# A change to a kernel

A Trainium2 kernel in raw Bass. Each change is traced through the code before it is run; then its result is given, and at the end why.

## The inputs

From the reference program:

~~~python
kernel_name = 'mk_perceiver_d2_seqx_r2_9aad09'
~~~

The reference program's inputs, by name, type and shape:

~~~text
x: float32 [16, 64, 512]
ctx_512: float32 [16, 1601, 256]
L0_xattn_Wq: float32 [512, 512]
L0_xattn_bq: float32 [512]
L0_xattn_Wk: float32 [256, 512]
L0_xattn_bk: float32 [512]
L0_xattn_Wv: float32 [256, 512]
L0_xattn_bv: float32 [512]
L0_xattn_Wo: float32 [512, 512]
L0_xattn_bo: float32 [512]
L0_attn_W_logA: float32 [16, 1, 32]
L0_attn_b_logA: float32 [16, 1]
L0_attn_W_XBC: float32 [16, 160, 32]
L0_attn_b_XBC: float32 [16, 160]
L0_attn_W_gate: float32 [16, 32, 32]
L0_attn_b_gate: float32 [16, 32]
L0_attn_W_out: float32 [512, 512]
L0_attn_b_out: float32 [512]
L0_ffn_router_w: float32 [16, 512]
L0_ffn_router_b: float32 [16]
L0_ffn_w1: float32 [2048, 512]
L0_ffn_b1: float32 [2048]
L0_ffn_w2: float32 [512, 2048]
L0_ffn_b2: float32 [512]
L1_xattn_Wq: float32 [512, 512]
L1_xattn_bq: float32 [512]
L1_xattn_Wk: float32 [256, 512]
L1_xattn_bk: float32 [512]
L1_xattn_Wv: float32 [256, 512]
L1_xattn_bv: float32 [512]
L1_attn_Wq: float32 [512, 64]
L1_attn_Wk: float32 [512, 64]
L1_attn_Wv: float32 [512, 512]
L1_ffn_w_gate: float32 [1536, 512]
L1_ffn_w_up: float32 [1536, 512]
L1_ffn_w_down: float32 [512, 1536]
~~~

## The kernel

This version passes the check below. Parts that the changes do not touch are left out, as marked.

~~~python
from contextlib import ExitStack
import numpy as np
import concourse.bass as bass
from concourse import mybir
F32 = mybir.dt.float32
BF16 = mybir.dt.bfloat16
I16 = mybir.dt.int16
U16 = mybir.dt.uint16
ALU = mybir.AluOpType
ACT = mybir.ActivationFunctionType
AX = mybir.AxisListType.X
P = 128
B, L, D = 16, 64, 512
TOK = B * L
NT = TOK // P
# ... lines 16 to 24 left out
QW = 401
# ... lines 26 to 30 left out
ROWS = P // NROW
WKW = (2 * NROW - 1) * ROWS
# ... lines 33 to 38 stand in the diff
QMAX = 32767.0
class Kit:
# ... lines 41 to 47 stand in the diff
        self.w2 = nc.dram_tensor("ffn_w2_parts", (P, 2, NB, D), BF16, kind="Internal").ap()
        self.queries = nc.dram_tensor("q_rows", (B, P // 4, 4 * 2 * KD * L), BF16, kind="Internal").ap()
        self.scratch = {n: nc.dram_tensor(f"parts_{n}", (P, 2, WCOLS), BF16, kind="Internal").ap()
                        for n in Dequant.MATRICES}
    def sb(self, ctx, name, shape, dt=F32):
        return ctx.enter_context(self.nc.sbuf_tensor(name, shape, dt))
    def ps(self, ctx, name, shape, dt=F32):
        return ctx.enter_context(self.nc.psum_tensor(name, shape, dt))
# ... lines 56 to 68 stand in the diff
            pe.matmul(bank[:, 0:2 * P], pattern[:, 0:P], pattern, start=True, stop=True)
    def clear_semaphores(self):
# ... lines 71 to 73 left out
class Norm:
    def __init__(self, k, ctx, name, x, ident, banks, xT, loaded=None, xhat=None, split=None, home=None):
# ... lines 76 to 86 stand in the diff
            self.rstd = home[:, 8 * NT:9 * NT].rearrange("p (t n) -> p t n", t=NT)
            self.small = home[:, 9 * NT:13 * NT].rearrange("p (a t) -> p a t", a=4)
        self.xhat = k.sb(ctx, name + "_xhat", [P, NT, D]) if xhat is None else xhat
        self.s_stats = k.sem(ctx, name + "_stats_done")
        self.s_var = k.sem(ctx, name + "_var_done")
        self.s_root = k.sem(ctx, name + "_root_done")
        self.s_hat = k.sem(ctx, name + "_xhat_done")
# ... lines 94 to 109 stand in the diff
        ve, root, r, u = (self.small[:, n, :] for n in range(4))
        dve.tensor_scalar(ve, self.meanvar[:, :, 1], EPS, None, ALU.add).then_inc(self.s_var, 1)
        dve.wait_ge(self.s_root, 1)
        dve.reciprocal(r, root).then_inc(self.s_var, 1)
        dve.wait_ge(self.s_var, 2)
        dve.tensor_tensor(u, r, r, ALU.mult).then_inc(self.s_var, 1)
        dve.wait_ge(self.s_var, 3)
        dve.tensor_tensor(u, u, ve, ALU.mult).then_inc(self.s_var, 1)
        dve.wait_ge(self.s_var, 4)
        dve.tensor_scalar(u, u, -0.5, 1.5, ALU.mult, ALU.add).then_inc(self.s_var, 1)
        dve.wait_ge(self.s_var, 5)
        dve.tensor_tensor(self.rstd[:, :, 0], r, u, ALU.mult).then_inc(self.s_var, 1)
        dve.wait_ge(self.s_var, 6)
    def hat_on_vector(self, dve, tiles):
        for t in tiles:
            dve.tensor_scalar(self.xhat[:, t, :], self.x[:, t, :], self.meanvar[:, t, 0:1],
                              self.rstd[:, t, :], ALU.subtract, ALU.mult).then_inc(self.s_hat, 1)
# ... lines 127 to 129 left out
    def turn_on_tensor(self, pe, t, ready=None):
# ... lines 131 to 133 left out
        for j in range(KD):
            last = pe.transpose(self.banks[t % len(self.banks)][:, j * P:(j + 1) * P],
                                self.xhat[:, t, j * P:(j + 1) * P], self.ident[:])
        last.then_inc(self.s_turned, 1)
    def on_scalar(self, nc, act):
        self.root_on_scalar(nc, act)
# ... lines 140 to 145 stand in the diff
        act.wait_ge(self.s_turned, t + 1)
        for dst in (self.xT,) if self.split is None else (self.xT, self.split[0]):
# ... lines 148 to 156 left out
class SharedNorm(Norm):
    HALF = NT // 2
    BY_SCALAR = (2, 4, 6)
# ... lines 160 to 167 stand in the diff
        eng.wait_ge(self.s_xT, sum(t < tiles for t in self.BY_SCALAR))
        eng.wait_ge(self.s_xT_dve, sum(t < tiles for t in self.BY_VECTOR))
    def turn_on_tensor(self, pe, t):
# ... lines 171 to 176 left out
        for j in range(KD):
            last = pe.transpose(self.banks[t % len(self.banks)][:, j * P:(j + 1) * P],
# ... lines 179 to 187 stand in the diff
            act.wait_ge(self.s_turned, t + 1)
# ... lines 189 to 198 stand in the diff
                            self.banks[t % len(self.banks)][:].rearrange("p (j n) -> p j n", j=KD)).then_inc(self.s_xT_dve, 1)
PROJ = []
# ... lines 201 to 205 left out
NPROJ = len(PROJ)
# ... lines 207 to 216 left out
def batch_plan(b):
    slots = []
    for p in range(NPAIR if b < B else 4):
        steps = [("proj", n) for n in range(*SLICES[p])] if b < B - 1 else []
        if b == B - 1:
            steps.append(("tile", p - 1) if p else ("bias", 0))
        if 2 <= NPAIR * b + p < NPAIR * B + 2:
# ... lines 224 to 226 left out
        if b == B and p == 3:
# ... lines 228 to 230 left out
PLANS = [batch_plan(b) for b in range(B + 1)]
RING_BASE = [NPROJ]
for _plan in PLANS:
    RING_BASE.append(RING_BASE[-1] + sum(1 for s in _plan for e in s if e[0] != "pv"))
def ring_events(b, p):
    g = RING_BASE[b] + sum(1 for s in PLANS[b][:p] for e in s if e[0] != "pv")
    groups = 0
    for e in PLANS[b][p]:
        if e[0] == "pv":
            yield e, None, False
        else:
            yield e, g, groups == EXP_AFTER and b < B
# ... lines 243 to 246 left out
def cross0_batches(k, ident, tri, low, qT, wk, wv, bk, catT, bvT, wo):
    nc, d = k.nc, k.d
    with ExitStack() as ctx:
# ... lines 250 to 261 left out
        last = kT[:, 0].rearrange("p s m n -> p (s m n)").bitcast(F32)
# ... lines 263 to 270 left out
        home_x = k.x
# ... lines 272 to 286 left out
        scores = score[:].rearrange("p (c n) -> p c n", c=4)[:, :, 0:QW]
        ring = [k.ps(ctx, f"x0_ring{n}", [P, 512]) for n in range(RING)]
        pv = k.ps(ctx, "x0_pv", [P, 512])
        s_x = [k.sem(ctx, f"q0_x_in{n}") for n in range(2)]
# ... lines 291 to 303 left out
        norm = Norm(k, ctx, "q0", x, ident, quarter[0:2], xT, lambda t: (s_x[t // 4], 16), xhat=x, home=norm_home)
# ... lines 305 to 310 stand in the diff
        set_ph = k.sem(ctx, "x0_prob_pad_set")
# ... lines 312 to 315 left out
        ring_free = k.sem(ctx, "x0_ring_free")
# ... lines 317 to 331 left out
        x_done = k.sem(ctx, "o0_x_done")
        block = ctx.enter_context(nc.Block())
        ctxT = d["ctxT"].rearrange("b (j p) n -> p b j n", p=P)
        PAIRS = NPAIR * B
        LAST = PAIRS - NPAIR
        OUTS = [next(g for e, g, _ in ring_events(b + 1, 2) if e[0] == "out") for b in range(B)]
        OUT = OUTS[B - 2]
        BIAS = next(g for e, g, _ in ring_events(B - 1, 0) if e[0] == "bias")
# ... lines 340 to 342 left out
        def _(sp):
            def load_chunk(b, c, ready):
                if b >= B:
# ... lines 346 to 350 left out
            def load_queries(b, free):
                if b >= B:
# ... lines 353 to 359 left out
            for n in range(2):
                sp.dma_start(x[:, 4 * n:4 * n + 4, :], xv[:, 4 * n:4 * n + 4, :]).then_inc(s_x[n], 16)
# ... lines 362 to 426 left out
        def _(pool):
# ... lines 428 to 496 left out
        def _(pe):
# ... lines 498 to 622 left out
        def _(act):
            def project_hi(n, par, g):
                kind, c, m = PROJ[n]
                act.wait_ge(ring_full, g + 1)
                if kind == "K":
                    n0, w = QW * c, QUARTERS[c][1]
                    nc.scalar.activation(kT[:, par, 0, m, n0:n0 + w], ring[g % RING][:, 0:w], ACT.Identity,
                                         bias=bk[:, KD * turned(c) + m:KD * turned(c) + m + 1]).then_inc(hi_done, 1)
# ... lines 631 to 634 left out
            def exps(g):
# ... lines 636 to 638 left out
                nc.scalar.activation(prob[:, g % 2, :].rearrange("p (c n) -> p c n", n=QW), scores, ACT.Exp,
                                     bias=nmax[:, g % 2:g % 2 + 1],
# ... lines 641 to 652 left out
            for b, plan in enumerate(PLANS):
                for p in range(len(plan)):
# ... lines 655 to 657 left out
                    for e, g, vector in ring_events(b, p):
# ... lines 659 to 668 left out
                        if e[0] == "out":
                            act.wait_ge(hi_done, g)
                            act.wait_ge(ring_full, g + 1)
                            nc.scalar.copy(shares_of[e[1] == B - 1], ring[g % RING][:, 4 * L:8 * L]).then_inc(hi_done, 1)
                            continue
                        if vector or e[0] in ("tile", "bias"):
# ... lines 675 to 680 left out
        def _(dve):
# ... lines 682 to 685 left out
            def project_hi(n, par, g):
                kind, c, m = PROJ[n]
                dve.wait_ge(ring_full, g + 1)
                if kind == "K":
                    n0, w = QW * c, QUARTERS[c][1]
                    dve.tensor_scalar(kT[:, par, 0, m, n0:n0 + w], ring[g % RING][:, 0:w],
                                      bk[:, KD * turned(c) + m:KD * turned(c) + m + 1], None, ALU.add).then_inc(hi_done, 1)
# ... lines 693 to 696 left out
            def project_lo(n, par, g):
                kind, c, m = PROJ[n]
                dve.wait_ge(hi_done, g + 1)
                if kind == "K":
                    n0, w = QW * c, QUARTERS[c][1]
                    dve.scalar_tensor_tensor(
                        kT[:, par, 1, m, n0:n0 + w], ring[g % RING][:, 0:w],
                        bk[:, KD * turned(c) + m:KD * turned(c) + m + 1],
                        kT[:, par, 0, m, n0:n0 + w], ALU.add, ALU.subtract).then_inc(ring_free, 1)
                else:
                    kw = PTILES[m][1]
                    dve.tensor_tensor(v[0:kw, par, m, :, 1, :],
                                      ring[g % RING][0:kw, :].rearrange("p (h d) -> p h d", h=H),
                                      v[0:kw, par, m, :, 0, :], ALU.subtract).then_inc(ring_free, 1)
# ... lines 711 to 713 left out
            def residual(t):
                dve.wait_ge(x_in[t >= X_EARLY], 16 * (X_EARLY if t < X_EARLY else NT - X_EARLY))
                if t < NT - 1:
                    dve.wait_ge(ring_free, next(g for e, g, _ in ring_events(B - 1, t + 1) if e[0] == "tile") + 1)
# ... lines 718 to 724 stand in the diff
                dve.wait_ge(pv_done, g + 1)
                dve.tensor_reduce(sums_of[g >= LAST][:, g % NPAIR, :], pv[:, 0:2 * L].rearrange("p (s q) -> p q s", s=2), AX,
                                  ALU.add).then_inc(sum_done, 1)
# ... lines 728 to 737 left out
            dve.tensor_tensor(fold[:], half[:, :, 0, :], half[:, :, 1, :], ALU.add).then_inc(fold_set, 1)
# ... lines 739 to 746 left out
            for n, (m, c) in enumerate(qgroups):
                dve.wait_ge(s_q, n + 1)
                dve.tensor_scalar(qf[:, n % 2, :], quarter[2 + n % 2], bq[:, m:m + 1], float(DH) ** -0.5,
                                  ALU.add, ALU.mult).then_inc(s_qf, 1)
# ... lines 751 to 763 left out
            for b, plan in enumerate(PLANS):
                for p in range(len(plan)):
                    pair = NPAIR * b + p
                    if b < B:
                        dve.wait_ge(s_done, pair + 1)
                        dve.tensor_reduce(nmax[:, pair % 2:pair % 2 + 1], scores, mybir.AxisListType.XY, ALU.max,
# ... lines 770 to 772 left out
                    if b == B and p == 0:
                        low_of_last()
                    if b == B and p < 3:
                        for t in ((0, 1, 2), (3,), (4,))[p]:
                            residual(t)
                    for e, g, vector in ring_events(b, p):
# ... lines 779 to 782 left out
                        elif e[0] == "out":
                            dve.wait_ge(hi_done, g + 1)
                            dve.tensor_tensor(catT[:, :, L * e[1]:L * e[1] + L],
                                              ring[g % RING][:, 0:4 * L].rearrange("p (n q) -> p n q", n=4),
                                              shares_of[e[1] == B - 1].rearrange("p (n q) -> p n q", n=4), ALU.mult).then_inc(ring_free, 1)
                        elif e[0] in ("tile", "bias"):
                            t = e[1]
                            if e[0] == "bias":
# ... lines 791 to 796 stand in the diff
                                to, to_add = bo, bo
                            for n, done in ((0, hi_done), (D // 2, ring_free)):
                                w = slice(n, n + D // 2)
                                dve.tensor_tensor(to[:, w], ring[g % RING][:, w], to_add[:, w], ALU.add).then_inc(done, 1)
                    if b < B:
                        inverse(pair)
# ... lines 803 to 809 stand in the diff
XA = P + 4
SETS = (6, 0, 2)
def state_space(k, ident, tri, x):
    nc, d = k.nc, k.d
    with ExitStack() as ctx:
# ... lines 815 to 860 left out
        s_x = k.sem(ctx, "m_x_full")
# ... lines 862 to 874 left out
        s_yg = k.sem(ctx, "m_yg_done")
# ... lines 876 to 881 stand in the diff
        steps = [(w, g, c) for w in range(2) for g in range(KD) for c in range(2)]
# ... lines 883 to 888 left out
        def _(pool):
# ... lines 890 to 893 left out
            for i in range(16):
# ... lines 895 to 898 left out
                pool.tensor_tensor(fw_parts[:, u, 0], fw[:, u], zero[:].broadcast_to([P, 1024]), ALU.add).then_inc(s_fhi, 1)
# ... lines 900 to 902 left out
        def _(sp):
# ... lines 904 to 930 left out
            for i in range(16):
                for h, done in ((0, s_fhi), (1, s_flo)):
                    sp.wait_ge(done, i + 1)
# ... lines 934 to 944 left out
        def _(pe):
# ... lines 946 to 1036 left out
        def _(act):
# ... lines 1038 to 1060 left out
        def _(dve):
            norm.on_vector(dve)
            dve.wait_ge(s_w, 16 * 6)
            for t in range(NT):
                dve.wait_ge(s_x, t + 1)
                if t >= 2:
                    dve.wait_ge(s_xn, t - 1)
                dve.tensor_tensor(xb[:, t % 2, :].rearrange("p (b g n) -> p b g n", b=2, g=2), projected(t)[:, :, :, 0:P],
                                  bX[:].rearrange("p (b g n) -> p b g n", b=2, g=2), ALU.add).then_inc(s_xb, 1)
                dve.tensor_tensor(la[:, t, :].rearrange("p (b g n) -> p b g n", b=2, g=2), projected(t)[:, :, :, P:XA],
                                  bA[:].rearrange("p (b g n) -> p b g n", b=2, g=2), ALU.add).then_inc(s_la, 1)
# ... lines 1072 to 1076 left out
            dve.tensor_scalar(barred[:], tri[:].unsqueeze(1).broadcast_to([P, 4, P]), -BARRED, BARRED,
                              ALU.mult, ALU.add).then_inc(s_bar, 1)
            dve.wait_ge(s_c, 1)
            for n in range(2):
# ... lines 1081 to 1091 left out
                dve.tensor_scalar(minus3[part_rows, c], cum3[part_rows, c], -1.0, None, ALU.mult).then_inc(s_cumT, 1)
            dve.wait_ge(s_b, 16 * 5)
            for n in range(2 * KD):
                dve.wait_ge(s_g, n + 1)
                dve.tensor_scalar(gT[:, n // 2, 512 * (n % 2):512 * (n % 2) + 512], banks[4 + n % 2],
                                  bG[:, n // 2:n // 2 + 1], None, ALU.add).then_inc(s_gT, 1)
            def gated(n):
                t, g = units[n]
                dve.wait_ge(s_y, n + 1)
                dve.tensor_tensor(yg[:, g, t * P:(t + 1) * P], banks[6 + n % 2][:, 0:P],
                                  gT[:, g, t * P:(t + 1) * P], ALU.mult).then_inc(s_yg, 1)
            def mixed(n):
# ... lines 1104 to 1107 left out
                for r in range(2):
                    last = dve.tensor_tensor(mix[:, n % 2, r::2, :], dec[:, n % 2, r::2, :],
                                             banks[2 + 2 * (n % 2) + r][:, 0:2 * P].rearrange("p (a i) -> p a i", a=2),
                                             ALU.mult)
                last.then_inc(s_mix, 1)
            for n, (t, g) in enumerate(units):
# ... lines 1114 to 1116 left out
                if 4 <= n < 4 + NT:
                    dve.tensor_tensor(x[:, n - 4, :], x[:, n - 4, :], bO[:], ALU.add).then_inc(s_xo, 1)
# ... lines 1119 to 1128 stand in the diff
TOPK = NB // 4
MASKED = 3
def block_ffn(k, ident, x, wqk, bqk):
    nc, d = k.nc, k.d
    with ExitStack() as ctx:
        h = k.sb(ctx, "f_h", [P, 2, NB, TOK], BF16)
        early = h[:, 0].rearrange("p a n -> p (a n)").bitcast(F32)
        xhat = early[:, 0:NT * D].rearrange("p (t n) -> p t n", t=NT)
# ... lines 1137 to 1175 left out
        s_hhi = k.sem(ctx, "f_h_hi_done")
        s_hlo = k.sem(ctx, "f_h_lo_done")
# ... lines 1178 to 1183 stand in the diff
        norm = Norm(k, ctx, "f", x, ident, banks[0:2], xT, xhat=xhat, split=(xs[:, 0], xs[:, 1]))
        block = ctx.enter_context(nc.Block())
# ... lines 1186 to 1192 left out
        def _(sp):
# ... lines 1194 to 1210 left out
        def _(pool):
            pool.memset(lower[:], 1.0).then_inc(s_set, 1)
            pool.wait_ge(s_set, 1)
            pool.affine_select(out=lower[:], in_=lower[:], compare_op=ALU.is_ge, fill=0.0, base=-1,
# ... lines 1215 to 1222 left out
        def _(pe):
# ... lines 1224 to 1306 left out
        def _(act):
# ... lines 1308 to 1316 left out
            for n, (blk, c) in enumerate(groups):
# ... lines 1318 to 1320 left out
                nc.scalar.activation(masked[:, n % MASKED, :], hidden_banks[n % 6][:], ACT.Relu,
                                     bias=b1[:, blk:blk + 1]).then_inc(s_masked, 1)
# ... lines 1323 to 1336 left out
        def _(dve):
# ... lines 1338 to 1346 left out
            def softmax(c):
# ... lines 1348 to 1360 left out
                dve.tensor_tensor(p, p, wide(s[:, 2]), ALU.mult).then_inc(s_v[c], 1)
# ... lines 1362 to 1366 left out
            def below(c):
                dve.wait_ge(s_v[c], 7)
                dve.tensor_tensor(beats[:, 1], beats[:, 0], lower[:].unsqueeze(1).broadcast_to([P, 4, NB, NB]),
                                  ALU.mult).then_inc(s_v[c], 1)
            def beaten(c):
                dve.wait_ge(s_v[c], 8)
                dve.tensor_reduce(rank[:, 0, tiles(c), :], beats[:, 1], AX, ALU.add).then_inc(s_v[c], 1)
            def beating(c):
                dve.wait_ge(s_v[c], 8)
                dve.tensor_reduce(rank[:, 1, tiles(c), :], beats[:, 1].rearrange("p t i j -> p t j i"), AX,
                                  ALU.add).then_inc(s_v[c], 1)
            def masked_of(c):
# ... lines 1379 to 1383 left out
                dve.scalar_tensor_tensor(mask[:, tiles(c), :], rank[:, 2, tiles(c), :], float(NB - 1 - TOPK),
                                         order[:].broadcast_to([P, 4, NB]), ALU.add, ALU.is_lt).then_inc(s_v[c], 1)
            def turned_mask(c):
                dve.wait_ge(s_mtt, c + 1)
                dve.tensor_scalar(maskT[:, 512 * c:512 * c + 512], banks[c][0:NB, :], -1.0, OFF,
                                  ALU.add, ALU.mult).then_inc(s_mtc, 1)
# ... lines 1390 to 1402 left out
            for n in range(len(groups)):
                if n == SECOND:
                    turned_mask(1)
                if n >= NB and n - NB < NT:
                    dve.tensor_tensor(x[:, n - NB, :], x[:, n - NB, :], b2[:], ALU.add).then_inc(s_xo, 1)
# ... lines 1408 to 1412 left out
            for t in range(NT):
                for slot in range(len(groups) + 3 * t, len(groups) + 3 * t + 3):
                    for i in dq.fronts(slot):
# ... lines 1416 to 1424 stand in the diff
        qk = k.sb(ctx, "y_qk", [P, NT, KC, P])
# ... lines 1426 to 1432 left out
def cross1_queries(k, ident, x, wqk, bqk, qk, cq, cT, cT_in, cn, cn_in):
    nc, d = k.nc, k.d
    with ExitStack() as ctx:
# ... lines 1436 to 1446 left out
        s_x = k.sem(ctx, "yq_x_done")
        norm = SharedNorm(k, ctx, "yq", x, ident, banks[0:2] + banks[4:8], xT)
# ... lines 1449 to 1451 left out
        def _(sp):
# ... lines 1453 to 1461 left out
        def _(pe):
# ... lines 1463 to 1481 left out
        def _(act):
            norm.on_scalar(nc, act)
        @block.vector
        def _(dve):
            def keyed_out(n):
                m, c = kgroups[n]
                dve.wait_ge(s_k, n + 1)
                dve.tensor_scalar(qk[:, 4 * c:4 * c + 4, m, :], keyed[n][:].rearrange("p (t q) -> p t q", q=P),
                                  bqk[:, m:m + 1], None, ALU.add).then_inc(s_qk, 1)
# ... lines 1491 to 1493 left out
            def value_bias(t):
                dve.tensor_tensor(x[:, t, :], x[:, t, :], bv[:], ALU.add).then_inc(s_x, 1)
# ... lines 1496 to 1508 left out
            dve.tensor_scalar(cq[:], banks[6][:, 0:NT], bqk[:, KC:KC + 1], None, ALU.add).then_inc(s_x, 1)
def cross1_batches(k, ident, x, qk, cq, cT, cT_in, cn, cn_in):
    nc, d = k.nc, k.d
    with ExitStack() as ctx:
# ... lines 1513 to 1531 left out
        s_pv = k.sem(ctx, "y_pv_full")
# ... lines 1533 to 1538 stand in the diff
        ctxN = d["ctx"].rearrange("b p n -> p b n")
        @block.sync
        def _(sp):
            def load(u, par, ready):
                sp.wait_ge(s_s, ready)
                sp.dma_start(qs[:, par], qk[:, bass.ds(u, 1)].rearrange("p a j q -> p (a j) q")).then_inc(qs_in[par], 16)
                for s in range(2):
                    src = ctxT[:, bass.ds(2 * u + s, 1)].rearrange("p a j n -> p (a j) n")
                    sp.dma_start(cT[:, par, s], src).then_inc(cT_in[par], 16)
                sp.wait_ge(s_pv, ready)
                for s in range(2):
                    src = ctxN[:, bass.ds(2 * u + s, 1)].rearrange("p a n -> p (a n)")
# ... lines 1551 to 1564 left out
        def _(pe):
            def tile(u, par, scores, products):
                if scores:
# ... lines 1568 to 1582 left out
                if products:
# ... lines 1584 to 1619 left out
                    if not (isinstance(u, int) and u == 1):
                        pe.wait_ge(s_x, u - 1)
# ... lines 1622 to 1626 left out
        def _(act):
            def tile(u, par, scores, products):
# ... lines 1629 to 1637 left out
                if scores:
                    act.wait_ge(s_m, 3 * u + 3)
                    nc.scalar.activation(prob[:, par, :], score[:, 0:NK], ACT.Exp, bias=stat[:, par, 2:3],
# ... lines 1641 to 1648 left out
        def _(dve):
            def tile(u, par, scores, products):
                if scores:
                    dve.wait_ge(s_s, u + 1)
                    dve.tensor_reduce(stat[:, par, 0:1], score[:, 0:NK], AX, ALU.max).then_inc(s_m, 1)
                    dve.wait_ge(s_m, 3 * u + 1)
                    share = cq[:, u:u + 1] if isinstance(u, int) else cq[:, bass.ds(u, 1)]
# ... lines 1656 to 1661 stand in the diff
                    dve.reciprocal(rinv[:], stat[:, other, 3:4]).then_inc(s_inv, 1)
                    dve.wait_ge(s_inv, u)
                    dve.wait_ge(s_pv, u)
                    dve.tensor_scalar(o[:], pv[:, 0:CD], rinv[:], None, ALU.mult).then_inc(s_o, 1)
                    dve.wait_ge(s_wo, u)
                    if isinstance(u, int):
                        xt = x[:, u - 1, :]
# ... lines 1669 to 1675 stand in the diff
    nc, d = k.nc, k.d
    with ExitStack() as ctx:
# ... lines 1678 to 1696 left out
        s_e = k.sem(ctx, "s_exp_done")
        s_t = k.sem(ctx, "s_turned")
# ... lines 1699 to 1704 stand in the diff
        block = ctx.enter_context(nc.Block())
        @block.sync
        def _(sp):
# ... lines 1708 to 1715 left out
        def _(pe):
# ... lines 1717 to 1729 left out
            def scores(c):
# ... lines 1731 to 1741 left out
            def outputs(t):
                pe.wait_ge(s_vc, t + 1)
                pe.wait_ge(s_tc, t // HALF + 1)
                if t >= 2:
                    pe.wait_ge(s_x, t - 1)
# ... lines 1747 to 1776 left out
        def _(act):
# ... lines 1778 to 1780 left out
            def exps(c):
                act.wait_ge(s_b, c + 1)
                for t in range(HALF * c, HALF * c + HALF):
                    nc.scalar.activation(prob[:, t, :], sc[:, t, :], ACT.Exp, bias=stat[:, 1, t:t + 1],
# ... lines 1785 to 1793 left out
        def _(dve):
# ... lines 1795 to 1799 left out
            for c in range(2):
                part = slice(HALF * c, HALF * c + HALF)
                dve.wait_ge(s_s, c + 1)
                dve.tensor_tensor(sc[:, part, :], banks[4 + c][:].rearrange("p (t n) -> p t n", t=HALF),
                                  low[:].unsqueeze(1).broadcast_to([P, HALF, P]), ALU.add).then_inc(s_sc, 1)
# ... lines 1805 to 1807 left out
                dve.tensor_scalar(stat[:, 1, part], stat[:, 0, part], -float(DQ) ** -0.5, None, ALU.mult).then_inc(s_b, 1)
# ... lines 1809 to 1811 left out
                                banks[6 + c][:].rearrange("p (t q) -> p t q", q=P)).then_inc(s_tc, 1)
            dve.wait_ge(s_e, NT)
# ... lines 1814 to 1823 stand in the diff
WCOLS = NF * D // P
class Dequant:
# ... lines 1826 to 1829 left out
    def __init__(self, k, ctx, stage):
# ... lines 1831 to 1843 left out
        self.s_out = [k.sem(ctx, f"w_out{n}") for n in range(self.PARTS)]
# ... lines 1845 to 1862 left out
    def on_sync(self, sp, between, other_loads):
# ... lines 1864 to 1868 left out
        def turn(i):
            u = i % self.PARTS
            if i >= self.PARTS:
                sp.wait_ge(self.s_out[u], 16 * (i // self.PARTS))
            for h, done in ((0, self.s_hi), (1, self.s_lo)):
                sp.wait_ge(done, i + 1)
# ... lines 1875 to 1891 left out
        for n in range(self.PARTS):
            sp.wait_ge(self.s_out[n], 16 * (self.count // self.PARTS))
    def front_on_vector(self, dve, i):
# ... lines 1895 to 1900 left out
        dve.tensor_scalar(s, s, 1.0 / 7.0, 1e-12, ALU.mult, ALU.max).then_inc(self.s_unit, 1)
# ... lines 1902 to 1904 left out
        dve.tensor_tensor(blocks, blocks, inv.unsqueeze(2).broadcast_to([P, 512 // QB, QB]),
                          ALU.mult).then_inc(self.s_unit, 1)
        dve.wait_ge(self.s_unit, 5 * i + 4)
        dve.tensor_scalar(w, w, ROUND, ROUND + 7.0, ALU.add, ALU.min).then_inc(self.s_unit, 1)
        dve.wait_ge(self.s_unit, 5 * i + 5)
        dve.scalar_tensor_tensor(blocks, blocks, ROUND, s.unsqueeze(2).broadcast_to([P, 512 // QB, QB]),
                                 ALU.subtract, ALU.mult).then_inc(self.s_back, 1)
# ... lines 1912 to 1920 left out
def quant_ffn(k, ident, x, wug, wd, s_w):
    nc, d = k.nc, k.d
    with ExitStack() as ctx:
# ... lines 1924 to 1926 left out
        xhat = early[:, 0:NT * D].rearrange("p (t n) -> p t n", t=NT)
# ... lines 1928 to 1935 left out
        amax = k.sb(ctx, "g_amax", [P, 5, 2 * MF])
# ... lines 1937 to 1946 stand in the diff
        s_all = k.sem(ctx, "g_peak_all")
# ... lines 1948 to 1966 left out
        s_x = k.sem(ctx, "g_x_done")
        s_st = k.sem(ctx, "g_stored")
        norm = Norm(k, ctx, "g", x, ident, banks, None, xhat=xhat)
# ... lines 1970 to 1978 left out
        def _(sp):
            out = k.out.rearrange("(t p) n -> p t n", p=P)
            for t in range(NT):
                sp.wait_ge(s_x, t + 1)
# ... lines 1983 to 1985 left out
        def _(pool):
            pool.memset(big[:], ROUND).then_inc(s_big, 1)
            pool.wait_ge(s_peak, 1)
            pool.partition_all_reduce(peak[:, 0, 1:2], peak[:, 0, 0:1], P, bass.bass_isa.ReduceOp.max).then_inc(s_all, 1)
        @block.tensor
        def _(pe):
# ... lines 1992 to 2022 left out
            for n, (m, at) in enumerate(HALVES):
                pe.wait_ge(s_ol, n + 1)
                for t in range(at.start // P, at.stop // P):
# ... lines 2026 to 2028 left out
                    if m == MF - 1:
# ... lines 2030 to 2040 stand in the diff
            for t in range(NT):
                act.wait_ge(norm.s_turned, t + 1)
                nc.scalar.activation(uT[:, :, t * P:(t + 1) * P], banks[t][:].rearrange("p (j n) -> p j n", j=KD),
                                     ACT.Identity, bias=big[:], scale=unit[:, 0, 1:2]).then_inc(norm.s_xT, 1)
# ... lines 2045 to 2049 left out
            def rounded(dst, src, n, done):
                nc.scalar.activation(dst, src, ACT.Identity, bias=big[:], scale=unit[:, n, 1:2]).then_inc(done, 1)
# ... lines 2052 to 2085 left out
        def _(dve):
# ... lines 2087 to 2091 left out
                dve.wait_ge(s_all, n + 1)
            def unit_of(n, count):
# ... lines 2094 to 2103 stand in the diff
                part = slice(NT // 2 * n, NT // 2 * n + NT // 2)
                dve.tensor_reduce(amax[:, 0, part], xhat[:, part, :], AX, ALU.max,
# ... lines 2106 to 2129 left out
            def chain(c):
                if 2 <= c <= MF + 1:
                    i = c - 2
                    dve.wait_ge(s_sg, i + 1)
                    dve.tensor_scalar(tmp[:, i % NB_T, :], tmp[:, i % NB_T, :], 65535.0 / 65536.0, ROUND / 65536.0,
                                      ALU.min, ALU.add).then_inc(s_s2, 1)
                    dve.wait_ge(s_s2, i + 1)
                    dve.tensor_tensor(gate[:, i, :], fraction[:, i % NB_T, :], whole[1][:, i, :],
                                      ALU.mult).then_inc(s_gs, 1)
# ... lines 2139 to 2155 left out
            dve.tensor_scalar(unit[:, 2, 2:3], peak[:, 2, 1:2], unit[:, 1, 0:1], 2.0 ** -16 / QMAX,
                              ALU.mult, ALU.mult).then_inc(s_unit, 1)
# ... lines 2158 to 2162 left out
            dve.tensor_scalar(unit[:, 2, 1:2], unit[:, 2, 3:4], unit[:, 1, 0:1], 2.0 ** -16,
                              ALU.mult, ALU.mult).then_inc(s_unit, 1)
# ... lines 2165 to 2167 left out
            dve.tensor_tensor(unit[:, 3, 2:3], unit[:, 2, 0:1], unit[:, 3, 0:1], ALU.mult).then_inc(s_unit, 1)
            dve.wait_ge(s_unit, 11)
            dve.tensor_scalar(unit[:, 3, 3:4], unit[:, 3, 2:3], 1.0 / QMAX, None, ALU.mult).then_inc(s_unit, 1)
# ... lines 2171 to 2173 left out
            for m in range(MF):
                dve.wait_ge(s_h1, m + 1)
                dve.wait_ge(s_u1, m + 1)
                dve.tensor_tensor(gate[:, m, :], whole[1][:, m, :], whole[0][:, m, :], ALU.mult).then_inc(s_h2, 1)
# ... lines 2178 to 2183 left out
            dve.tensor_scalar(unit[:, 4, 0:1], peak[:, 4, 1:2], unit[:, 3, 3:4], 1e-12, ALU.mult,
# ... lines 2185 to 2188 left out
            dve.tensor_tensor(unit[:, 4, 1:2], unit[:, 4, 2:3], unit[:, 3, 2:3], ALU.mult).then_inc(s_unit, 1)
# ... lines 2190 to 2195 left out
            for t in range(NT):
                dve.wait_ge(s_y, t + 1)
                dve.scalar_tensor_tensor(x[:, t, :], banks[t][:], unit[:, 4, 0:1], x[:, t, :], ALU.mult,
                                         ALU.add).then_inc(s_x, 1)
def cross0(k, ident, tri, low, x):
    d = k.d
    with ExitStack() as c0:
        catT = k.sb(c0, "catT", [P, 4, TOK])
        bvT = k.sb(c0, "bvT", [P, 4])
        qT = x[:].rearrange("p t n -> p (t n)").bitcast(BF16).rearrange("p (b h m q) -> p b h m q", b=B, h=2, m=KD)
# ... lines 2206 to 2210 left out
def build(nc, d, out):
    k = Kit(nc, d, out)
    with ExitStack() as ctx:
        ident = k.sb(ctx, "ident", [P, P])
        tri = k.sb(ctx, "tri", [P, P])
        low = k.sb(ctx, "low", [P, P])
# ... lines 2217 to 2222 stand in the diff
            wqk = k.sb(both, "wqk", [P, KD, CD + 1])
# ... lines 2224 to 2232 left out
def load_small(k, pairs):
    nc = k.nc
    with ExitStack() as ctx:
# ... lines 2236 to 2238 left out
        def _(sp):
# ... lines 2240 to 2259 left out
    ctx = i["ctx_512"]
# ... lines 2261 to 2304 left out
~~~

## The check

Each version is built for the chip and then run in the instruction-level simulator with its race detector on. The run must end, and the outputs must be finite and agree with the reference within bounds. A version can fail by a data race, a semaphore race, a deadlock, NaN or inf, wrong values, a read of memory that it has not written, or a refusal by the build. The simulator fills memory that was never written with NaN and refuses most reads of bytes that still belong to an earlier tile.

## Change 1, to the kernel above

~~~diff
--- before.py
+++ after.py
@@ -33,6 +33,8 @@
 def turned(c):
     return c * NROW // 4
 EPS = 1e-5
+ROOT_SEED = 1597463007.0
+I32 = mybir.dt.int32
 ROUND = 12582912.0
 BARRED = 1e38
 FAR = -3.0e38
@@ -41,7 +43,7 @@
     def __init__(self, nc, d, out):
         self.nc, self.d, self.out = nc, d, out
         self.used = []
-        self.stats = None
+        self.stats = self.meanvar = self.rstd = self.shift = None
         self.x = None
         self.picks = nc.dram_tensor("head_picks", (P, H * P), BF16, kind="Internal").ap()
         self.w1 = nc.dram_tensor("ffn_w1_parts", (4, P, 2, KD, 512), BF16, kind="Internal").ap()
@@ -56,13 +58,37 @@
     def sem(self, ctx, name):
         self.used.append(self.nc.alloc_semaphore(name=name))
         return self.used[-1]
-    def tile_stats(self, dve, x, t, done):
+    def tile_stats(self, dve, x, t, done, counted):
         dve.wait_ge(*done)
         if isinstance(t, int):
-            dve.bn_stats(self.stats[:, t, :], x[:, t, :])
+            dve.bn_stats(self.stats[:, t, :], x[:, t, :]).then_inc(counted, 1)
         else:
             dve.bn_stats(self.stats[:, bass.ds(t, 1), :].rearrange("p a n -> p (a n)"),
-                         x[:, bass.ds(t, 1), :].rearrange("p a n -> p (a n)"))
+                         x[:, bass.ds(t, 1), :].rearrange("p a n -> p (a n)")).then_inc(counted, 1)
+    def norm_scales(self, dve, first, last, step, base):
+        ve, r, u = self.meanvar[:, first:last, 1], self.rstd[:, first:last, 0], self.shift[:, first:last]
+        if base:
+            dve.wait_ge(step, base)
+        for t in range(first, last):
+            dve.bn_aggr(self.meanvar[:, t, :], self.stats[:, t, :]).then_inc(step, 1)
+        done = base + last - first
+        dve.wait_ge(step, done)
+        dve.tensor_scalar(ve, ve, EPS, None, ALU.add).then_inc(step, 1)
+        dve.wait_ge(step, done + 1)
+        dve.tensor_scalar(r.bitcast(I32), ve.bitcast(I32), 1, None, ALU.logical_shift_right).then_inc(step, 1)
+        dve.wait_ge(step, done + 2)
+        dve.tensor_scalar(r.bitcast(I32), r.bitcast(I32), -1.0, ROOT_SEED, ALU.mult, ALU.add).then_inc(step, 1)
+        done += 3
+        for _ in range(3):
+            dve.wait_ge(step, done)
+            dve.scalar_tensor_tensor(u, r, -0.5, r, ALU.mult, ALU.mult).then_inc(step, 1)
+            dve.wait_ge(step, done + 1)
+            dve.tensor_tensor(u, u, ve, ALU.mult).then_inc(step, 1)
+            dve.wait_ge(step, done + 2)
+            dve.scalar_tensor_tensor(r, u, 1.5, r, ALU.add, ALU.mult).then_inc(step, 1)
+            done += 3
+        dve.wait_ge(step, done)
+        dve.scalar_tensor_tensor(u, self.meanvar[:, first:last, 0], -1.0, r, ALU.mult, ALU.mult).then_inc(step, 1)
     def keep_busy(self, pe, ident, bank, count):
         pattern = ident[:].bitcast(BF16)
         for _ in range(count):
@@ -76,11 +102,9 @@
         self.split = split
         self.x, self.ident, self.banks, self.xT = x, ident, banks, xT
         self.loaded = loaded
+        self.k = k
         if home is None:
-            self.stats = k.sb(ctx, name + "_stats", [P, NT, 6]) if loaded else k.stats
-            self.meanvar = k.sb(ctx, name + "_meanvar", [P, NT, 2])
-            self.rstd = k.sb(ctx, name + "_rstd", [P, NT, 1])
-            self.small = k.sb(ctx, name + "_small", [P, 4, NT])
+            self.meanvar, self.rstd = k.meanvar, k.rstd
         else:
             self.stats = home[:, 0:6 * NT].rearrange("p (t n) -> p t n", t=NT)
             self.meanvar = home[:, 6 * NT:8 * NT].rearrange("p (t n) -> p t n", t=NT)
@@ -94,16 +118,24 @@
         self.s_low = k.sem(ctx, name + "_low_done")
         self.s_turned = k.sem(ctx, name + "_turned")
         self.s_xT = k.sem(ctx, name + "_xT_done")
+    LAST_SCALES = 14
     def on_vector(self, dve):
-        self.small_on_vector(dve)
-        self.hat_on_vector(dve, range(NT))
+        if self.loaded:
+            self.small_on_vector(dve)
+            self.hat_on_vector(dve, range(NT))
+        else:
+            self.hat_on_vector(dve, range(NT // 2))
+            self.last_scales_on_vector(dve)
+            self.hat_on_vector(dve, range(NT // 2, NT))
+    def last_scales_on_vector(self, dve):
+        self.k.norm_scales(dve, NT - 1, NT, self.s_var, 0)
+        dve.wait_ge(self.s_var, self.LAST_SCALES)
     def small_on_vector(self, dve):
-        before = NT if self.loaded else 0
-        if self.loaded:
-            for t in range(NT):
-                dve.wait_ge(*self.loaded(t))
-                dve.bn_stats(self.stats[:, t, :], self.x[:, t, :]).then_inc(self.s_stats, 1)
-            dve.wait_ge(self.s_stats, before)
+        before = NT
+        for t in range(NT):
+            dve.wait_ge(*self.loaded(t))
+            dve.bn_stats(self.stats[:, t, :], self.x[:, t, :]).then_inc(self.s_stats, 1)
+        dve.wait_ge(self.s_stats, before)
         for t in range(NT):
             dve.bn_aggr(self.meanvar[:, t, :], self.stats[:, t, :]).then_inc(self.s_stats, 1)
         dve.wait_ge(self.s_stats, before + NT)
@@ -140,6 +172,8 @@
         for t in range(NT):
             self.turned_on_scalar(nc, act, t)
     def root_on_scalar(self, nc, act):
+        if not self.loaded:
+            return
         act.wait_ge(self.s_var, 1)
         nc.scalar.activation(self.small[:, 1, :], self.small[:, 0, :], ACT.Sqrt).then_inc(self.s_root, 1)
     def turned_on_scalar(self, nc, act, t):
@@ -160,8 +194,7 @@
     BY_VECTOR = (0, 1, 3, 5, 7)
     def __init__(self, k, ctx, name, x, ident, banks, xT):
         super().__init__(k, ctx, name, x, ident, banks, xT)
-        self.shift = k.sb(ctx, name + "_shift", [P, NT])
-        self.s_shift = k.sem(ctx, name + "_shift_done")
+        self.shift = k.shift
         self.s_hat_act = k.sem(ctx, name + "_xhat_scalar_done")
         self.s_xT_dve = k.sem(ctx, name + "_xT_vector_done")
     def wait_turned(self, eng, tiles):
@@ -179,9 +212,9 @@
                                 self.xhat[:, t, j * P:(j + 1) * P], self.ident[:])
         last.then_inc(self.s_turned, 1)
     def on_scalar(self, nc, act):
-        self.root_on_scalar(nc, act)
-        act.wait_ge(self.s_shift, 1)
         for t in range(self.HALF, NT):
+            if t == NT - 1:
+                act.wait_ge(self.s_var, self.LAST_SCALES)
             nc.scalar.activation(self.xhat[:, t, :], self.x[:, t, :], ACT.Identity, bias=self.shift[:, t:t + 1],
                                  scale=self.rstd[:, t, :]).then_inc(self.s_hat_act, 1)
         for t in self.BY_SCALAR:
@@ -189,10 +222,8 @@
             nc.scalar.copy(self.xT[:, :, t * P:(t + 1) * P],
                            self.banks[t % len(self.banks)][:].rearrange("p (j n) -> p j n", j=KD)).then_inc(self.s_xT, 1)
     def on_vector(self, dve):
-        self.small_on_vector(dve)
-        dve.scalar_tensor_tensor(self.shift[:], self.meanvar[:, :, 0], -1.0, self.rstd[:, :, 0], ALU.mult,
-                                 ALU.mult).then_inc(self.s_shift, 1)
         self.hat_on_vector(dve, range(self.HALF))
+        self.last_scales_on_vector(dve)
         for t in self.BY_VECTOR:
             dve.wait_ge(self.s_turned, t + 1)
             dve.tensor_copy(self.xT[:, :, t * P:(t + 1) * P],
@@ -305,6 +336,7 @@
         qgroups = [(m, c) for m in range(KD) for c in range(TOK // 512)]
         ctx_in = [k.sem(ctx, f"x0_ctx_in{n}") for n in range(2)]
         spilled = k.sem(ctx, "x0_q_spilled")
+        stats_done = k.sem(ctx, "x0_tiles_counted")
         qp_in = [k.sem(ctx, f"x0_qp_in{n}") for n in range(2)]
         set_done = k.sem(ctx, "x0_set")
         set_pad = k.sem(ctx, "x0_pad_set")
@@ -718,7 +750,7 @@
                 dve.tensor_tensor(home_x[:, t, :], home_x[:, t, :], kept[t] if t < NT - 1 else bo,
                                   ALU.add).then_inc(x_done, 1)
                 if t < NT - 1:
-                    k.tile_stats(dve, home_x, t, (x_done, t + 1))
+                    k.tile_stats(dve, home_x, t, (x_done, t + 1), stats_done)
                 else:
                     dve.wait_ge(x_done, NT)
             def summed(g):
@@ -791,6 +823,8 @@
                                 dve.wait_ge(bo_in, 16)
                             elif t == 0:
                                 dve.wait_ge(ring_free, BIAS + 1)
+                            elif t == NT - 1:
+                                k.norm_scales(dve, 0, NT - 1, stats_done, NT - 1)
                             dve.wait_ge(ring_full, g + 1)
                             to, to_add = (kept[t], bo) if t < NT - 1 else (home_x[:, t, :], home_x[:, t, :])
                             if e[0] == "bias":
@@ -803,7 +837,7 @@
                     if b == B and p == 2:
                         for t in range(5, NT):
                             residual(t)
-            k.tile_stats(dve, home_x, NT - 1, (ring_free, RING_BASE[B + 1]))
+            k.tile_stats(dve, home_x, NT - 1, (ring_free, RING_BASE[B + 1]), stats_done)
 def load_x_again(k, sp, x, s_in):
     sp.dma_start(x[:], k.d["x"].rearrange("(t p) n -> p t n", p=P)).then_inc(s_in, 16)
 NS = 64
@@ -876,6 +910,7 @@
         s_o = k.sem(ctx, "m_o_full")
         s_xo = k.sem(ctx, "m_xo")
         s_out = k.sem(ctx, "m_out")
+        s_stats = k.sem(ctx, "m_tiles_counted")
         norm = Norm(k, ctx, "m", x, ident, banks[0:2], xT)
         yg = norm.xhat[:].rearrange("p t n -> p (t n)").rearrange("p (g n) -> p g n", g=KD)
         block = ctx.enter_context(nc.Block())
@@ -1119,10 +1154,12 @@
             for n in range(len(units) - 3, len(units)):
                 gated(n)
             for t in range(NT):
+                if t == NT - 1:
+                    k.norm_scales(dve, 0, NT - 1, s_stats, NT - 1)
                 dve.wait_ge(s_xo, NT)
                 dve.wait_ge(s_o, t + 1)
                 dve.tensor_tensor(x[:, t, :], x[:, t, :], banks[6 + t % 2][:], ALU.add).then_inc(s_out, 1)
-                k.tile_stats(dve, x, t, (s_out, t + 1))
+                k.tile_stats(dve, x, t, (s_out, t + 1), s_stats)
 TERMS = ((0, 0), (1, 0), (0, 1))
 NB, BW = 16, 128
 OFF = 1e30
@@ -1178,6 +1215,7 @@
         s_y = k.sem(ctx, "f_y_full")
         s_xo = k.sem(ctx, "f_x_bias")
         s_out = k.sem(ctx, "f_out")
+        s_stats = k.sem(ctx, "f_tiles_counted")
         s_late = k.sem(ctx, "f_next_in")
         s_next = k.sem(ctx, "f_next_full")
         s_nextc = k.sem(ctx, "f_next_done")
@@ -1416,9 +1454,11 @@
                         dq.front_on_vector(dve, i)
                     for i in dq.turns(slot):
                         dq.low_on_vector(dve, i)
+                if t == NT - 1:
+                    k.norm_scales(dve, 0, NT - 1, s_stats, NT - 1)
                 dve.wait_ge(s_y, t + 1)
                 dve.tensor_tensor(x[:, t, :], x[:, t, :], out_banks[t][:], ALU.add).then_inc(s_out, 1)
-                k.tile_stats(dve, x, t, (s_out, t + 1))
+                k.tile_stats(dve, x, t, (s_out, t + 1), s_stats)
 def cross1(k, ident, x, wqk, bqk):
     nc, d = k.nc, k.d
     with ExitStack() as ctx:
@@ -1533,6 +1573,7 @@
         s_inv = k.sem(ctx, "y_inv_done")
         s_o = k.sem(ctx, "y_o_done")
         s_wo = k.sem(ctx, "y_wout_full")
+        s_stats = k.sem(ctx, "y_tiles_counted")
         s_x = k.sem(ctx, "y_x_done")
         block = ctx.enter_context(nc.Block())
         ctxT = d["ctxT"].rearrange("b (j p) n -> p b j n", p=P)
@@ -1656,6 +1697,8 @@
                     dve.tensor_tensor(stat[:, par, 1:2], stat[:, par, 0:1], share, ALU.add).then_inc(s_m, 1)
                     dve.wait_ge(s_m, 3 * u + 2)
                     dve.tensor_tensor(stat[:, par, 2:3], share, stat[:, par, 1:2], ALU.subtract).then_inc(s_m, 1)
+                if not scores:
+                    k.norm_scales(dve, 0, NT - 1, s_stats, NT - 1)
                 if products:
                     other = 1 - par
                     dve.wait_ge(s_e, u)
@@ -1669,7 +1712,7 @@
                     else:
                         xt = x[:, bass.ds(u - 1, 1), :].rearrange("p a n -> p (a n)")
                     dve.tensor_tensor(xt, xt, wb[:], ALU.add).then_inc(s_x, 1)
-                    k.tile_stats(dve, x, u - 1, (s_x, u))
+                    k.tile_stats(dve, x, u - 1, (s_x, u), s_stats)
             each_tile(dve, tile)
 DQ = 64
 def self1(k, ident, low, x, wug, wd, w_in):
@@ -1699,6 +1742,7 @@
         s_tc = k.sem(ctx, "s_turned_done")
         s_r = k.sem(ctx, "s_inv_done")
         s_o = k.sem(ctx, "s_o_full")
+        s_stats = k.sem(ctx, "s_tiles_counted")
         s_x = k.sem(ctx, "s_x_done")
         norm = SharedNorm(k, ctx, "sn", x, ident, banks[0:6], xT)
         HALF = NT // 2
@@ -1814,10 +1858,12 @@
             dve.reciprocal(stat[:, 3, :], stat[:, 2, :]).then_inc(s_r, 1)
             dve.wait_ge(s_r, 1)
             for t in range(NT):
+                if t == NT - 1:
+                    k.norm_scales(dve, 0, NT - 1, s_stats, NT - 1)
                 dve.wait_ge(s_o, t + 1)
                 dve.scalar_tensor_tensor(x[:, t, :], banks[2 + t % 2][:], stat[:, 3, t:t + 1], x[:, t, :],
                                          ALU.mult, ALU.add).then_inc(s_x, 1)
-                k.tile_stats(dve, x, t, (s_x, t + 1))
+                k.tile_stats(dve, x, t, (s_x, t + 1), s_stats)
 NF = 1536
 MF = NF // P
 QB = 32
@@ -1937,10 +1983,8 @@
         peak = k.sb(ctx, "g_peak", [P, 5, 2])
         unit = k.sb(ctx, "g_unit", [P, 5, 4])
         big = k.sb(ctx, "g_round", [P, 1])
-        shift = k.sb(ctx, "g_shift", [P, NT])
         banks = [k.ps(ctx, f"g_bank{n}", [P, 512]) for n in range(8)]
         s_big = k.sem(ctx, "g_round_set")
-        s_shift = k.sem(ctx, "g_shift_done")
         s_hat2 = k.sem(ctx, "g_xhat_scalar_done")
         s_spread = k.sem(ctx, "g_peak_spread")
         s_peak = k.sem(ctx, "g_peak")
@@ -2030,11 +2074,10 @@
                         last.then_inc(s_y, 1)
         @block.scalar
         def _(act):
-            act.wait_ge(norm.s_var, 1)
-            nc.scalar.activation(norm.small[:, 1, :], norm.small[:, 0, :], ACT.Sqrt).then_inc(norm.s_root, 1)
-            act.wait_ge(s_shift, 1)
             for t in range(NT // 2, NT):
-                nc.scalar.activation(xhat[:, t, :], x[:, t, :], ACT.Identity, bias=shift[:, t:t + 1],
+                if t == NT - 1:
+                    act.wait_ge(norm.s_var, norm.LAST_SCALES)
+                nc.scalar.activation(xhat[:, t, :], x[:, t, :], ACT.Identity, bias=k.shift[:, t:t + 1],
                                      scale=norm.rstd[:, t, :]).then_inc(s_hat2, 1)
             act.wait_ge(s_big, 1)
             act.wait_ge(s_unit, 2)
@@ -2094,10 +2137,8 @@
                 dve.tensor_scalar(unit[:, n, 0:1], peak[:, n, 1:2], 1.0 / QMAX, 1e-12, ALU.mult, ALU.max).then_inc(s_unit, 1)
                 dve.wait_ge(s_unit, count)
                 dve.reciprocal(unit[:, n, 1:2], unit[:, n, 0:1]).then_inc(s_unit, 1)
-            norm.small_on_vector(dve)
-            dve.scalar_tensor_tensor(shift[:], norm.meanvar[:, :, 0], -1.0, norm.rstd[:, :, 0], ALU.mult,
-                                     ALU.mult).then_inc(s_shift, 1)
             norm.hat_on_vector(dve, range(NT // 2))
+            norm.last_scales_on_vector(dve)
             dve.wait_ge(norm.s_hat, NT // 2)
             for n, done in ((0, norm.s_hat), (1, s_hat2)):
                 dve.wait_ge(done, NT // 2)
@@ -2217,6 +2258,9 @@
         x = k.sb(ctx, "x", [P, NT, D])
         k.x = x
         k.stats = k.sb(ctx, "x_stats", [P, NT, 6])
+        k.meanvar = k.sb(ctx, "x_meanvar", [P, NT, 2])
+        k.rstd = k.sb(ctx, "x_rstd", [P, NT, 1])
+        k.shift = k.sb(ctx, "x_shift", [P, NT])
         cross0(k, ident, tri, low, x)
         state_space(k, ident, tri, x)
         with ExitStack() as both:
~~~

### Trace

1. Hunks in order.
- `ROOT_SEED`, `I32`: new constants. `Kit`: new fields `meanvar`, `rstd`, `shift`.
- `tile_stats`: takes `counted` and increments it. `norm_scales` is new: it touches `stats`, `meanvar`, `rstd`, `shift` and a step semaphore.
- `Norm.__init__`: without a home it uses the shared `k.meanvar` and `k.rstd`; `small` and its own `stats` go.
- `on_vector` splits; `last_scales_on_vector` is new; `small_on_vector` serves only `loaded`; `root_on_scalar` returns early.
- `SharedNorm`: `shift` is `k.shift`; `s_shift` goes; ScalarE waits on `s_var` only for tile 7.
- `cross0_batches`, `state_space`, `block_ffn`, `cross1_batches`, `self1`: one new semaphore each, and `norm_scales(dve, 0, NT - 1, ..., NT - 1)` near the last tile.
- `quant_ffn`: own shift, its semaphore and the Sqrt go. `build`: three SBUF tensors, 64 + 32 + 32 bytes per partition.

2. Counts, with NT = 1024/128 = 8. The last-tile call has first 7, last 8, base 0. `bn_aggr` gives 1, EPS 2, shift 3, seed 4, then three rounds of three give 13, and the final `u` write gives 14. `LAST_SCALES = 14` matches. The seven-tile call has base 7: seven `bn_aggr` reach 14, then 15, 16, 17, nine more reach 26, and `u` makes 27. The last `tile_stats` makes 28, which nothing printed waits for.

3. Do the internal waits cover every VectorE read after write? The DRAIN does not make a same-engine read after write safe, per the Trainium skill's VectorE page, so each link needs its wait. EPS waits `done` = 14, after every aggregation. The shift waits 15 and the seed waits 16. Then `done` = 17: `u` waits 17, `u*ve` waits 18, `r` waits 19, and the next round waits 20. The closing line `dve.wait_ge(step, done)` waits 26 before `r` is read for the shift. Every link has its own value, all raised by VectorE in one order, so no wait can be met by a foreign increment.

4. Is the arithmetic right? Bits shifted right by one, negated, plus 1597463007 form the usual inverse root seed. Shift is raw-bit and exact on the 32-bit lane. The second instruction runs in fp32: operands near 5e8 and 1.6e9 lose up to some tens or a hundred units, about 1e-5 of a 2^23 binade, harmless for a seed off by at most about 3.4 percent. The result near 1.07e9 fits int32. Each round does `u = -0.5*r*r`, `u *= ve`, `r = (u + 1.5)*r`, the Newton step. Errors go 3.4e-2, 1.8e-3, 5e-6, fp32 rounding. `ve` is overwritten by variance plus EPS, but `hat_on_vector` reads only `meanvar[:, t, 0:1]`. The shift is `mean * -1 * r`, as before.

5. Operands: `meanvar[:, first:last, 1]` has step 2, `rstd[..., 0]` step 1; both fp32 in SBUF starting at partition 0, and a same-width bitcast keeps 4-byte alignment. All inputs start in quadrant 0. No PSUM or port rule is touched.

6. `cross0_batches`: are seven statistics counted before the call? `residual` for 0 to 2 runs at p = 0, 3 at p = 1, 4 at p = 2, then `range(5, NT)` at the end of p = 2. Tiles 0 to 6 call `tile_stats`, giving 7. Tile 7's ring event must come later; its `to_add` is `home_x[:, 7]`, which needs `residual(7)`, and the plan has an `if b == B and p == 3:` branch whose body is not printed. The `elif t == NT - 1` arm cannot be hit by the bias event, whose t is 0. The increments come from VectorE itself, so this wait blocks on nobody else.

7. `state_space`, `block_ffn`, `self1`: at t = 7 seven `tile_stats` have been issued, so base 7 is reached. The calls stand before `wait_ge(s_o, 8)` or `wait_ge(s_y, 8)` and wait only on VectorE, so the partner engines cannot be held in a cycle.

8. `cross1_batches`: `if not scores` is decided while tracing. Products at u handle tile u - 1, so the trip without scores is u = 8, following tiles 0 to 6 at u = 1 to 7. The tile calls at u = 1 to 7 each add 1 to `s_stats`, giving 7. The new tensors are written there on whole static slices.

9. Shared buffers: can a write for the next norm hit a reader of the current one? In `self1`, ScalarE reads `rstd` and `shift` for tiles 4 to 7 at the start. VectorE rewrites tiles 0 to 6 only after `s_o` 7, whose attention results rest on all normalized tiles; `on_vector` also waits `s_turned` up to 8. The tensor-engine wait lines for the transposes are left out. In `state_space` and `block_ffn` the readers are VectorE's own hats, and before the rewrite VectorE waits for `s_x` or `s_xT` up to 8, which follow those hats. In `quant_ffn` and `yq`, no rewrite follows in the block.

10. Within the norm, VectorE writes index 7 of `meanvar`, `rstd`, `shift` while ScalarE reads 4 to 6: different bytes. ScalarE's tile 7 is held by `act.wait_ge(self.s_var, self.LAST_SCALES)`, and VectorE's hats for 4 to 7 follow the wait for 14.

11. Removed waits: `s_shift` ordered ScalarE behind scales computed in that block. Tiles 0 to 6 now come from the previous block; each stage opens its own `nc.Block()`, and `stats[:, 7]`, previously without any increment, already crossed that same boundary. Could `value_bias` overwrite x under ScalarE? VectorE first passes `s_turned` at 8, which follows all hats if the transposes wait in the left-out lines.

12. First readers and names: `k.meanvar`, `k.rstd`, `k.shift` are allocated before `cross0`, and tiles 0 to 6 are written in `cross0_batches` before `norm "m"` reads them; tile 7 is written by `last_scales_on_vector`. The order holds along the later stages: cross0 to m, m to f, f to yq, batches to sn, self1 to g. `q0` has `home` and `loaded` and keeps its own path, with `small` from `home`. `norm.small` in `quant_ffn` is gone with its only printed users.

13. Space: 128 bytes more live in `cross0`, where reuse of x and kT shows pressure, and in `cross1_batches`; in the blocks that build a norm without a home, removed tensors offset it. The total cannot be formed from the printed lines. Semaphores change by five new against three removed.

14. Weighing: no fault was found. The riskiest new access is ScalarE's read of `shift` and `rstd` at tile 7, closed by the wait for 14; residual doubt lies with unprinted space and integer immediate handling. The version is expected to pass.

Verdict before the run: it passes the check (chance of passing: 83 in 100).

### Result

The version passed the check. It also gave the right result on a Trainium2 chip.

## Why change 1 passed

A near version produced NaN or inf:

~~~text
NonfiniteError: x_shift has 338 nonfinite elements, 37.723214285714285%
~~~

From that version to this one:

~~~diff
--- before.py
+++ after.py
@@ -34,4 +34,6 @@
     return c * NROW // 4
 EPS = 1e-5
+ROOT_SEED = 1597463007.0
+I32 = mybir.dt.int32
 ROUND = 12582912.0
 BARRED = 1e38
@@ -65,21 +67,26 @@
                          x[:, bass.ds(t, 1), :].rearrange("p a n -> p (a n)")).then_inc(counted, 1)
     def norm_scales(self, dve, first, last, step, base):
-        var, r, u = self.meanvar[:, first:last, 1], self.rstd[:, first:last, 0], self.shift[:, first:last]
+        ve, r, u = self.meanvar[:, first:last, 1], self.rstd[:, first:last, 0], self.shift[:, first:last]
         if base:
             dve.wait_ge(step, base)
         for t in range(first, last):
             dve.bn_aggr(self.meanvar[:, t, :], self.stats[:, t, :]).then_inc(step, 1)
-        full = base + last - first
-        dve.wait_ge(step, full)
-        dve.tensor_scalar(r, var, EPS, -0.5, ALU.add, ALU.mult).then_inc(step, 1)
-        dve.wait_ge(step, full + 1)
-        dve.tensor_tensor(u, r, r, ALU.mult).then_inc(step, 1)
-        dve.wait_ge(step, full + 2)
-        dve.scalar_tensor_tensor(u, var, EPS, u, ALU.add, ALU.mult).then_inc(step, 1)
-        dve.wait_ge(step, full + 3)
-        dve.tensor_scalar(u, u, -0.5, 1.5, ALU.mult, ALU.add).then_inc(step, 1)
-        dve.wait_ge(step, full + 4)
-        dve.tensor_tensor(r, r, u, ALU.mult).then_inc(step, 1)
-        dve.wait_ge(step, full + 5)
+        done = base + last - first
+        dve.wait_ge(step, done)
+        dve.tensor_scalar(ve, ve, EPS, None, ALU.add).then_inc(step, 1)
+        dve.wait_ge(step, done + 1)
+        dve.tensor_scalar(r.bitcast(I32), ve.bitcast(I32), 1, None, ALU.logical_shift_right).then_inc(step, 1)
+        dve.wait_ge(step, done + 2)
+        dve.tensor_scalar(r.bitcast(I32), r.bitcast(I32), -1.0, ROOT_SEED, ALU.mult, ALU.add).then_inc(step, 1)
+        done += 3
+        for _ in range(3):
+            dve.wait_ge(step, done)
+            dve.scalar_tensor_tensor(u, r, -0.5, r, ALU.mult, ALU.mult).then_inc(step, 1)
+            dve.wait_ge(step, done + 1)
+            dve.tensor_tensor(u, u, ve, ALU.mult).then_inc(step, 1)
+            dve.wait_ge(step, done + 2)
+            dve.scalar_tensor_tensor(r, u, 1.5, r, ALU.add, ALU.mult).then_inc(step, 1)
+            done += 3
+        dve.wait_ge(step, done)
         dve.scalar_tensor_tensor(u, self.meanvar[:, first:last, 0], -1.0, r, ALU.mult, ALU.mult).then_inc(step, 1)
     def keep_busy(self, pe, ident, bank, count):
@@ -112,5 +119,5 @@
         self.s_turned = k.sem(ctx, name + "_turned")
         self.s_xT = k.sem(ctx, name + "_xT_done")
-    LAST_SCALES = 7
+    LAST_SCALES = 14
     def on_vector(self, dve):
         if self.loaded:
~~~

The easiest place to break is the starting value of the root, now that ScalarE's Sqrt and `dve.reciprocal` are gone from every norm but `q0`. `dve.tensor_scalar(r.bitcast(I32), r.bitcast(I32), -1.0, ROOT_SEED, ALU.mult, ALU.add)` keeps it right: after the one-bit shift it leaves `r` within a few percent of the inverse root for any positive `ve`, and three rounds bring that to fp32 rounding.

The near version seeded with `dve.tensor_scalar(r, var, EPS, -0.5, ALU.add, ALU.mult)`, so `r` is minus half the variance, and ran one round. With v for variance plus EPS, that gives -0.5v(1.5 - 0.125v³): -0.6875 at v = 1 where 1 is due, and 617.5 at v = 10 where about 0.316 is due. For large variances the scale therefore grows roughly as v⁴/16.

The message fits: 338 is 37.7232% of 896, which is 128 × 7, the seven columns of `shift` that the seven-tile call writes. Likely the blow-up fed later stages until `u` overflowed; the message names neither stage nor instruction. Newton's need for a near, positive seed comes from the arithmetic of the code. `LAST_SCALES` rose from 7 to 14 with the added steps, so ScalarE's tile 7 still waits for the last write.

The trace in hindsight. Step 4 decided it: it checked the seed, the sign of each round and the convergence. The near version's single round has the right form; what it lacks is the seed, and with it the convergence. Step 2's counts hold on recount: 1 + 3 + 9 + 1 = 14, and 7 + 7 + 3 + 9 + 1 = 27.

Step 6 rests on the unprinted body of the p = 3 branch, and steps 9 and 11 on unprinted transpose waits and some unprinted blocks. The passing run settles, for this build and simulator, the doubts of steps 13 and 14 over space and the integer immediate. The right result on the chip supports the seed arithmetic there too.

To carry over. When a hardware root is replaced by Newton rounds, compute the starting value for a small and a large variance, check its sign and distance from the root, and recount the semaphore constant against the number of steps.
